# A change to a kernel

A Trainium2 kernel in raw Bass. Each change is traced through the code before it is run; then its result is given, and at the end why.

## The inputs

From the reference program:

~~~python
kernel_name = 'mk_flamingo_gated_d1_seqx_r8_a310d7'
~~~

The reference program's inputs, by name, type and shape:

~~~text
x: float32 [64, 64, 128]
ctx_1024: float32 [64, 64, 128]
g_xattn: float32 [1]
g_ffn: float32 [1]
L0_xattn_Wq: float32 [1024, 128]
L0_xattn_Wk: float32 [1024, 128]
L0_xattn_Wv: float32 [1024, 128]
L0_xattn_Wu: float32 [128, 1024]
L0_xattn_bu: float32 [128]
L0_xattn_qn_w: float32 [64]
L0_xattn_qn_b: float32 [64]
L0_xattn_kn_w: float32 [64]
L0_xattn_kn_b: float32 [64]
L0_ffn_Wg: float32 [128, 8]
L0_ffn_W1: float32 [8, 128, 512]
L0_ffn_b1: float32 [8, 512]
L0_ffn_W2: float32 [8, 512, 128]
L0_ffn_b2: float32 [8, 128]
L0_ffn_Ws1: float32 [128, 512]
L0_ffn_bs1: float32 [512]
L0_ffn_Ws2: float32 [512, 128]
L0_ffn_bs2: float32 [128]
~~~

## The kernel

This version passes the check below. Parts that the changes do not touch are left out, as marked.

~~~python
import concourse.bass as bass
from concourse import mybir
from contextlib import ExitStack
F32 = mybir.dt.float32
F32R = mybir.dt.float32r
BF16 = mybir.dt.bfloat16
I32 = mybir.dt.int32
U32 = mybir.dt.uint32
ALU = mybir.AluOpType
ACT = mybir.ActivationFunctionType
AX = mybir.AxisListType
P = 128
B, S, D = 64, 64, 128
HEADS, HD = 16, 64
INNER = HEADS * HD
TOKENS = B * S
TILES = TOKENS // P
PAIRS = HEADS // 2
E, FF = 8, 512
NX = E + 1
CH = FF // P
GT = 4
CK = 4
GROUPS = TILES // GT
GN = GT * P
EARLY = 5
ROW = D + 2
BT = 8
NB = TILES // BT
XD = 4
RT = 256
SUB = RT // P
REGION = TOKENS + RT
NT = 2 * TOKENS // RT + E - 1
# ... lines 35 to 38 left out
def flamingo_block(nc, x, xT, ctxT, g_xattn, g_ffn, wqT, wkT, wvT, wuT, bu, qn_w, qn_b, kn_w, kn_b,
                   wg, w1, b1, w2, b2, ws1, bs1, ws2, bs2, out):
    with ExitStack() as stack:
        def sb(name, shape, dt=F32):
            return stack.enter_context(nc.sbuf_tensor(name, shape, dt))
# ... lines 44 to 49 left out
        x_res = sb("x_res", [P, TILES, D])
# ... lines 51 to 57 left out
        wu_sb = sb("wu_sb", [P, PAIRS, D])
# ... lines 59 to 79 left out
        bu_b = sb("bu_b", [P, D])
        tgbu = sb("tgbu", [P, D])
# ... lines 82 to 94 left out
        w2_sb = sb("w2_sb", [P, NX, CH, D])
        bs1_sb = sb("bs1_sb", [P, CH])
        late = w_raw[:, :, :].rearrange("p a n -> p (a n)")
        b1_cols = sb("b1_cols", [P, E * CH])
        b2_all = sb("b2_all", [P, E, D])
        o = 0
        router = {}
        for name, width in (("gp", BT * E), ("ge", BT * E), ("tie", BT * E), ("rest", BT * E), ("oh", 2 * BT * E), ("rank", BT * E),
                            ("hit", 2 * BT * E), ("gm", BT), ("gs", BT), ("den", BT), ("top", BT), ("e1", BT), ("lead", BT)):
# ... lines 104 to 106 left out
        gp, ge, tie, rest, rank = (router[n].rearrange("p (j e) -> p j e", j=BT) for n in ("gp", "ge", "tie", "rest", "rank"))
        oh, hit = (router[n].rearrange("p (c j e) -> p c j e", c=2, j=BT) for n in ("oh", "hit"))
# ... lines 109 to 112 left out
        act = wide[:, :, :].rearrange("p (u a) n -> p u (a n)", u=2).rearrange("p u (c n) -> p u c n", c=CH)
        rows_all = sb("rows_all", [P, TILES, ROW])
        row_T = sb("row_T", [P, 2, P])
        lg_all = sb("lg_all", [P, TILES, E])
        bn6_2 = sb("bn6_2", [P, 6])
        mv_2 = sb("mv_2", [P, TILES, 2])
        ve_2 = sb("ve_2", [P, TILES])
        rstd_2 = sb("rstd_2", [P, TILES])
        picked = sb("picked", [P, BT + 1, E], BF16)
        base = sb("base", [P, NB + 1, E])
        slot = sb("slot", [P, NB, 2, BT], I32)
        wtok = sb("wtok", [P, TILES, 2])
# ... lines 125 to 127 left out
        tok_i = sb("tok_i", [P, TILES], I32)
        before = sb("before", [P, P], BF16)
        ones_b = sb("ones_b", [P, P], BF16)
        tgbs2 = sb("tgbs2", [P, D])
# ... lines 132 to 135 left out
        tile_n = sb("tile_n", [P, NT])
        past = sb("past", [P, NT, E])
        sched = sb("sched", [P, 4, NT])
        sched_i = sb("sched_i", [P, 2, NT], I32)
        cnt_i = sb("cnt_i", [P, E], I32)
        cnt_f = sb("cnt_f", [P, E])
        i32s = sb("i32s", [P, 256], I32)
        PADS = (E + SPARE) * SUB
        pad_i = sb("pad_i", [P, PADS], I32)
        assert o + E * SUB * ROW <= 3 * INNER
        pad = late[:, o:o + E * SUB * ROW].rearrange("p (e a n) -> p e a n", e=E, a=SUB)
        SPARE_AT = TILES // 2
        spare_tiles = slice(SPARE_AT, SPARE_AT + SPARE * SUB)
        pad_s = rows_all[:, spare_tiles, :]
# ... lines 150 to 155 stand in the diff
        third_parts = spare_hi[:, 4 * FF:4 * FF + 2 * GN].rearrange("p (u n) -> p u n", u=2)
        homes = [(late, u) for u in range(3)]
        homes += [(xc_in[:, :, :, :].rearrange("p a b n -> p (a b n)"), u) for u in range(2)]
        homes += [(rows_all[:, :, :].rearrange("p t n -> p (t n)"), u) for u in range(GROUPS - 5)]
        y_in = [a[:, u * 2 * GN:(u + 1) * 2 * GN].rearrange("p (j c n) -> p j c n", j=GT, c=2) for a, u in homes]
        ps = [bank(f"ps{i}") for i in range(8)]
        const_in, wu_in, w2_in = sem("const_in"), sem("wu_in"), sem("w2_in")
        w1_in = halves("w1_in")
        w_in = [sem("wq_in"), sem("wk_in"), sem("wv_in")]
        x_first, x_in = sem("x_first"), sem("x_in")
# ... lines 166 to 186 left out
        f_t, f_hi, f_lo, h_done, act_ready, fy_done, f_x2 = (sem(n) for n in ("f_t", "f_hi", "f_lo", "h_done", "act_ready", "fy_done", "f_x2"))
        w1hi_ready = sem("w1hi_ready")
        ffw_ready, bias_in, gp_const, pad_zero, pad_ready, tok_back, run0 = (
            sem(n) for n in ("ffw_ready", "bias_in", "gp_const", "pad_zero", "pad_ready", "tok_back", "run0"))
        sc_step, cnt_ready, sched_ready, padded = sem("sc_step"), sem("cnt_ready"), sem("sched_ready"), sem("padded")
        r_in = [sem(f"r_in{k}") for k in range(4)]
        r_t, r_hi, r_lo, r_ix, r_w, r_h, r_act, r_y, r_yb = (
            sem(n) for n in ("r_t", "r_hi", "r_lo", "r_ix", "r_w", "r_h", "r_act", "r_y", "r_yb"))
        r_sent = [sem(f"r_sent{k}") for k in range(4)]
        o_in, o_a, o_b = [sem(f"o_in{g}") for g in range(GROUPS)], sem("o_a"), sem("o_b")
        o_w = sem("o_w")
        o_stored = sem("o_stored")
        routed = nc.dram_tensor("routed", [E * REGION + SPARE * RT, ROW], F32, kind="Internal").ap()
# ... lines 200 to 208 stand in the diff
                step(s)
        W1_PARTS = (slice(0, 176), slice(176, 352), slice(352, FF))
        W1_FIRST = 3
        W1_STEPS = range(W1_FIRST, W1_FIRST + NX * len(W1_PARTS))
        def w1_part(s):
            e, part = divmod(s - W1_FIRST, len(W1_PARTS))
            return e, W1_PARTS[part]
        def has(t):
            return 0 <= t < TILES
        def token_columns(t):
            at = t % CK * P
            return xc_in[:, t // CK % 2, :, at:at + P], 32 * (t // CK // 2 + 1)
        def eps_of(n, t):
            return eps_q[:, t % 4:t % 4 + 1] if n == 0 else eps[:, 1, 0:1]
        def batch_at(s, lag):
            b, at = divmod(s - lag, BT)
            return (b, at) if 0 <= b < NB - 1 else (None, 0)
        def r_slot(n):
            return n % 4, 16 * (n // 4 + 1)
        def parts(g):
            return third_parts if g == EARLY + 2 else g_parts[:, g % 2, :, :]
        def row_bank(n):
            return ps[7 - n % 2]
        def shared_banks(g):
            first = 2 * ((NT - 2) % 2) if g >= EARLY else 0
            return [ps[(first + c) % CH] for c in range(CH)]
        def result_bank(g):
            return ps[6 + (g - EARLY) % 2] if g >= EARLY else ps[6]
        def tile_of(a, t):
            return a[:, t, :] if isinstance(t, int) else a[:, bass.ds(t, 1), :].rearrange("p a d -> p (a d)")
        def col_of(a, t):
            return a[:, t:t + 1] if isinstance(t, int) else a[:, bass.ds(t, 1)]
        @block.sync
        def _(sp):
            first = TILES // 8
# ... lines 244 to 249 left out
            sp.dma_start(x_res[:, 0:first, :], x[:, 0:first, :]).then_inc(x_first, 16)
# ... lines 251 to 256 left out
            sp.dma_start(x_res[:, first:TILES, :], x[:, first:TILES, :]).then_inc(x_in, 16)
# ... lines 258 to 272 left out
            for s in range(TILES):
                c, at = divmod(s, CK)
                if at == 0 and c + 2 < TILES // CK:
# ... lines 276 to 283 left out
            sp.dma_start(b1_cols[:, :], b1).then_inc(bias_in, 16)
            sp.dma_start(b2_all[:, :, :].rearrange("p e n -> p (e n)"), b2.rearrange("(a e) n -> a (e n)", a=1).partition_broadcast(P).rearrange("p a n -> p (a n)")).then_inc(bias_in, 16)
            sp.wait_ge(cnt_ready, 1)
            for e in range(E):
                count = sp.value_load(cnt_i[0:1, e:e + 1], min_val=0, max_val=TOKENS)
                sp.dma_start(routed[bass.ds(count + e * REGION, RT), :].rearrange("(p a) n -> p a n", p=P), pad[:, e, :, :]).then_inc(padded, 16)
            sp.wait_ge(sched_ready, 1)
            sp.wait_ge(padded, 16 * (E + 1))
            sp.wait_ge(f_sent, 16 * 2 * TILES)
            for n in range(NT):
                b4, landed = r_slot(n)
                row = sp.value_load(sched_i[0:1, 1, n:n + 1], min_val=0, max_val=E * REGION + (SPARE - 1) * RT)
# ... lines 296 to 298 left out
                sp.dma_start(xs_in[:, b4, :, :], routed[bass.ds(row, RT), :].rearrange("(p a) n -> p a n", p=P)).then_inc(r_in[b4], 16)
            for k in range(4):
                sp.wait_ge(r_sent[k], 16 * SUB * len(range(k, NT, 4)))
            res_v = results[0:2 * TOKENS, :].rearrange("(p t c) d -> p t c d", p=P, c=2)
            for g in range(GROUPS):
                sp.dma_start(y_in[g], res_v[:, GT * g:GT * g + GT, :, :]).then_inc(o_in[g], 16)
            for g in range(GROUPS):
                sp.wait_ge(o_b, g + 1)
                sp.dma_start(out[:, GT * g:GT * (g + 1), :], x_res[:, GT * g:GT * (g + 1), :]).then_inc(o_stored, 16)
            sp.wait_ge(o_stored, 16 * GROUPS)
        @block.scalar
        def _(sc):
# ... lines 311 to 342 left out
            def log_variance(n, t):
                if has(t):
# ... lines 345 to 347 left out
                    nc.scalar.activation(ln_var[:, n, :], ss[:, n, :], ACT.Ln, bias=eps_of(n, t)).then_inc(ln_done[n], 1)
# ... lines 349 to 354 left out
            def transposed(n, j, t):
                if has(t):
# ... lines 357 to 361 left out
                    nc.scalar.activation(qk_T[:, n, 4 * j:4 * j + 4, :].rearrange("p a n -> p (a n)"), ps[6 + j][:, :],
                                         ACT.Identity, bias=lnw[:, 2 * n + 1:2 * n + 2], scale=lnw[:, 2 * n:2 * n + 1]).then_inc(T_ready[n][j], 1)
# ... lines 364 to 380 left out
                    nc.scalar.activation(prob_T[:, 4 * j:4 * j + 4, :].rearrange("p a n -> p (a n)"), ps[6 + j][:, :],
                                         ACT.Copy).then_inc(pt_ready[j], 1)
            def outputs(b, t):
                if has(t):
                    sc.wait_ge(o_done[b], t + 1)
                    if t >= 1:
                        sc.wait_ge(y_done, t)
                    nc.scalar.activation(o_T[:, :, b, :], ps[6 + b][:, :].rearrange("p (a n) -> p a n", a=PAIRS), ACT.Copy).then_inc(o_ready[b], 1)
            def expert_weights(s):
                if s in W1_STEPS:
# ... lines 391 to 400 stand in the diff
                    nc.scalar.activation(act[:, g % 2, c, :], shared_banks(g)[c][:, :], ACT.Silu, bias=bs1_sb[:, c:c + 1]).then_inc(act_ready, 1)
            def row_features(t):
                if has(t):
                    sc.wait_ge(nt_done, t + 1)
                    if t >= 2:
                        sc.wait_ge(lg_done, t - 1)
                    nc.scalar.activation(row_T[:, t % 2, :], ps[6][:, 0:P], ACT.Copy).then_inc(rT_ready, 1)
            def expert_exponentials(b):
                sc.wait_ge(f_sub, b + 1)
                nc.scalar.activation(ge, gp, ACT.Exp).then_inc(f_exp, 1)
            def second_exponentials(b):
                sc.wait_ge(f_top, b + 1)
                nc.scalar.activation(e1, top, ACT.Exp).then_inc(f_e1, 1)
            def route(s, lag):
# ... lines 415 to 421 stand in the diff
                if 2 <= g < EARLY + 2:
                    sc.wait_ge(h_done, CH * (g - 1))
                nc.scalar.activation(parts(g)[:, 0, :], ps[4][:, :], ACT.Copy).then_inc(f_hi, 1)
            def step(s):
                square(1, 1, s + 1)
                transposed(1, 0, s)
                square(1, 0, s + 1)
                transposed(1, 1, s)
                values(1, s)
# ... lines 431 to 443 left out
                route(s, ROUTE_LAG)
# ... lines 445 to 457 left out
            shared_silu(0)
# ... lines 459 to 461 left out
            expert_exponentials(NB - 1)
            second_exponentials(NB - 1)
            for g in range(1, EARLY):
                shared_silu(g)
                hi_part(g + 2)
            for g in range(EARLY + 2, GROUPS):
                hi_part(g)
            def row_hi(n):
                sc.wait_ge(r_t, n + 1)
                if n >= 2:
# ... lines 472 to 495 stand in the diff
                    t = GT * g + j
                    nc.scalar.activation(y_in[g][:, j, 1, :], y_in[g][:, j, 1, :], ACT.Copy, scale=wtok[:, t, 1:2]).then_inc(o_w, 1)
# ... lines 498 to 505 stand in the diff
            nc.gpsimd.memset(ident[:, :], 0.0).then_inc(ones_ready, 1)
            gp_.wait_ge(ones_ready, 1)
            nc.gpsimd.affine_select(out=ident[:, :], in_=ident[:, :], compare_op=ALU.not_equal, fill=1.0,
                                    base=0, pattern=[[-1, P]], channel_multiplier=1).then_inc(ident_ready, 1)
            gp_.wait_ge(ident_ready, 1)
            nc.gpsimd.tensor_scalar(centre[:, :], ident[:, :], -1.0 / P, None, ALU.add).then_inc(centre_ready, 1)
            nc.gpsimd.memset(expo[:, :, :], -0.5).then_inc(expo_ready, 1)
            nc.gpsimd.memset(eps[:, :, :], LN_EPS).then_inc(expo_ready, 1)
            nc.gpsimd.iota(first_i[:, :], pattern=[[-1, E]], base=E, channel_multiplier=0).then_inc(expo_ready, 1)
            nc.gpsimd.iota(ebase_i[:, :], pattern=[[REGION, E]], base=0, channel_multiplier=0).then_inc(expo_ready, 1)
            nc.gpsimd.iota(tok_i[:, :], pattern=[[2, TILES]], base=0, channel_multiplier=2 * TILES).then_inc(expo_ready, 1)
            nc.gpsimd.iota(i32s[:, 0:NT], pattern=[[1, NT]], base=0, channel_multiplier=0).then_inc(expo_ready, 1)
# ... lines 518 to 521 left out
            gp_.wait_ge(expo_ready, 10)
            nc.gpsimd.tensor_copy(first_e[:, :], first_i[:, :]).then_inc(gp_const, 1)
            nc.gpsimd.tensor_copy(base[:, 0, :], ebase_i[:, :]).then_inc(gp_const, 1)
            nc.gpsimd.tensor_copy(rows_all[:, :, D], tok_i[:, :]).then_inc(gp_const, 1)
            nc.gpsimd.tensor_copy(tile_n[:, :], i32s[:, 0:NT]).then_inc(gp_const, 1)
# ... lines 527 to 529 left out
            def second_rstd(t):
                if has(t):
                    gp_.wait_ge(mv2_ready, t + 1)
                    nc.gpsimd.tensor_tensor(ve_2[:, t:t + 1], mv_2[:, t, 1:2], eps[:, 0, 0:1], ALU.add).then_inc(ve2_ready, 1)
                    gp_.wait_ge(ve2_ready, t + 1)
                    nc.gpsimd.tensor_tensor(rstd_2[:, t:t + 1], ve_2[:, t:t + 1], expo[:, 0, 0:1], ALU.pow).then_inc(rstd2_ready, 1)
            def token_eps(t):
                if has(t):
                    gp_.wait_ge(mv_ready, t + 1)
                    if t >= 4:
                        gp_.wait_ge(rstd_ready[0], t - 3)
                    nc.gpsimd.tensor_scalar(eps_of(0, t), mv[:, t % 4, 1:2], LN_EPS, LN_EPS, ALU.add, ALU.mult).then_inc(epsq_ready, 1)
            def split_tokens(t):
                gp_.wait_ge(xhi_ready, t + 1)
# ... lines 544 to 548 left out
            def variance(n, t):
                if has(t):
                    gp_.wait_ge(ss_ready[n], t + 1)
                    if n == 0:
                        gp_.wait_ge(epsq_ready, t + 1)
                    nc.gpsimd.tensor_scalar(var_eps[:, n, :], ss[:, n, :], eps_of(n, t), None, ALU.add).then_inc(nw_step[n], 1)
            def newton_step(n, t):
                if has(t):
                    gp_.wait_ge(root_ready[n], t + 1)
                    nc.gpsimd.tensor_tensor(newton[:, n, :], root[:, n, :], root[:, n, :], ALU.mult).then_inc(nw_step[n], 1)
                    gp_.wait_ge(nw_step[n], 4 * t + 2)
                    nc.gpsimd.tensor_tensor(newton[:, n, :], newton[:, n, :], var_eps[:, n, :], ALU.mult).then_inc(nw_step[n], 1)
                    gp_.wait_ge(nw_step[n], 4 * t + 3)
                    nc.gpsimd.tensor_scalar(newton[:, n, :], newton[:, n, :], -0.5, 1.5, ALU.mult, ALU.add).then_inc(nw_step[n], 1)
                    gp_.wait_ge(nw_step[n], 4 * t + 4)
                    if t >= 1:
                        gp_.wait_ge(n_ready[n][0], t)
                        gp_.wait_ge(n_ready[n][1], t)
                    nc.gpsimd.tensor_tensor(rstd[:, n, :], root[:, n, :], newton[:, n, :], ALU.mult).then_inc(rstd_ready[n], 1)
            def normalise_rows(t):
                if has(t):
                    gp_.wait_ge(rinv_ready, t + 1)
                    pv = prob[:, :, :, :].rearrange("p a b n -> p (a b) n")
                    nc.gpsimd.tensor_tensor(pv, pv, rinv[:, :].unsqueeze(2).to_broadcast([P, 2 * PAIRS, S]), ALU.mult).then_inc(p_ready, 1)
            def output_bias(t):
                if has(t):
                    gp_.wait_ge(tgbu_ready, 1)
                    gp_.wait_ge(bn_done, t + 1)
                    nc.gpsimd.tensor_tensor(x_res[:, t, :], x_res[:, t, :], tgbu[:, :], ALU.add).then_inc(xp_ready, 1)
            def expert_weights(s):
                if s in W1_STEPS:
# ... lines 580 to 591 stand in the diff
            for j in range(2):
                gp_.wait_ge(w_hi_ready, 5 + j)
                nc.gpsimd.tensor_tensor(w_lo[:, 2, j * 512:(j + 1) * 512], w_raw[:, 2, j * 512:(j + 1) * 512],
                                        w_hi[:, 2, j * 512:(j + 1) * 512].bitcast(F32), ALU.subtract).then_inc(wv_ready, 1)
            def clear(a, index, at):
                nc.gpsimd.memset(a, 0.0).then_inc(pad_zero, 1)
                gp_.wait_ge(pad_zero, at)
                nc.gpsimd.tensor_copy(a[..., D], index).then_inc(pad_ready, 1)
            def padding(s):
                if s == PADS_AT:
                    gp_.wait_ge(run0, 1)
                    clear(pad, pad_i[:, 0:E * SUB].rearrange("p (e a) -> p e a", e=E), 1)
                if s == SPARES_AT:
                    gp_.wait_ge(gp_const, 6)
                    clear(pad_s, pad_i[:, E * SUB:PADS], 2)
                if s == SPARES_DONE_AT:
# ... lines 608 to 618 stand in the diff
                low_part(s + 3)
                second_rstd(s - 3)
                variance(0, s + 1)
                newton_step(0, s + 1)
                if s == LAST:
                    scatter(LAST + 1 - SCATTER_LAG)
                normalise_rows(s - 1)
            steps(step)
            after_steps = TILES + 1 - SCATTER_LAG
            output_bias(LAST - 1)
            second_rstd(LAST - 2)
            scatter(after_steps)
            normalise_rows(LAST)
            output_bias(LAST)
            scatter(after_steps + 1)
            second_rstd(LAST - 1)
# ... lines 635 to 646 stand in the diff
                gp_.wait_ge(r_yb, n + 1)
                for a in range(SUB):
                    gp_.indirect_dma_start(out=results[:, :], out_offset=bass.IndirectOffsetOnAxis(ap=xs_ix[:, b4, a:a + 1], axis=0),
                                           in_=yb[:, b4, a, :], in_offset=None).then_inc(r_sent[b4], 16)
        @block.vector
        def _(ve):
            heads = HEADS // 2
            def by_head(a):
                return a.rearrange("p (h d) -> p h d", d=HD)
            def less_mean(n, j, source):
# ... lines 657 to 659 left out
            def weight_rest(n, j, value):
                at = slice(j * 512, (j + 1) * 512)
                ve.wait_ge(w_centred, value)
                ve.wait_ge(w_hi_ready, value)
                nc.vector.tensor_tensor(w_lo[:, n, at], w_raw[:, n, at], w_hi[:, n, at].bitcast(F32), ALU.subtract).then_inc(w_ready, 1)
            def query_sums(j):
                ve.wait_ge(wc_done, j + 1)
                nc.vector.tensor_reduce(w_mean[:, 0, j * heads:(j + 1) * heads], by_head(ps[j][:, :]), AX.X, ALU.add).then_inc(w_step, 1)
            ve.wait_ge(w_in[1], 16)
            nc.vector.tensor_reduce(w_mean[:, 1, :], by_head(w_raw[:, 1, :]), AX.X, ALU.add).then_inc(w_step, 1)
# ... lines 670 to 682 left out
            def token_statistics(t):
                if has(t):
                    if t == 0:
                        ve.wait_ge(x_first, 16)
                    if t == TILES // 8:
# ... lines 688 to 695 left out
            def residual(t):
                if has(t):
                    ve.wait_ge(y_done, t + 1)
                    ve.wait_ge(xp_ready, t + 1)
                    nc.vector.scalar_tensor_tensor(x_res[:, t, :], ps[7][:, 0:D], tg[:, 0:1], x_res[:, t, :], ALU.mult, ALU.add).then_inc(y_read, 1)
# ... lines 701 to 708 left out
            def sum_squares(n, t):
                if has(t):
# ... lines 711 to 714 left out
                    nc.vector.tensor_reduce(ss[:, n, :], sq[:, n, :].rearrange("p (h d) -> p h d", h=HEADS), AX.X, ALU.add).then_inc(ss_ready[n], 1)
# ... lines 716 to 724 left out
            def maximum(j, t):
                if has(t):
                    ve.wait_ge(s_done, t + 1)
                    nc.vector.tensor_reduce(mx[:, j, :], ps[4 + j][:, :].rearrange("p (a n) -> p a n", a=PAIRS), AX.X, ALU.max).then_inc(mx_ready[j], 1)
# ... lines 729 to 736 left out
            def row_sums(t):
                if has(t):
                    ve.wait_ge(exp_ready, t + 1)
                    nc.vector.tensor_reduce(sm[:, :], prob[:, :, :, :].rearrange("p a b n -> p (a b) n"), AX.X, ALU.add).then_inc(sum_ready, 1)
# ... lines 741 to 746 left out
            def normalise(t):
                if has(t):
# ... lines 749 to 751 left out
                    nc.vector.tensor_scalar(rows_all[:, t, 0:D], x_res[:, t, :], mv_2[:, t, 0:1], rstd_2[:, t:t + 1],
# ... lines 753 to 758 left out
            def after(ins):
                choice[0] += 1
                ins.then_inc(f_step, 1)
                ve.wait_ge(f_step, choice[0])
            def by_expert(a):
                return a.unsqueeze(2).to_broadcast([P, BT, E])
            first_of = first_e[:, :].unsqueeze(1).to_broadcast([P, BT, E])
            def less_highest(b):
                ve.wait_ge(lg_ready, BT * (b + 1))
                lg = lg_all[:, BT * b:BT * b + BT, :]
                after(nc.vector.tensor_reduce(gm, lg, AX.X, ALU.max))
# ... lines 770 to 786 stand in the diff
            def take_ranks(b):
                ve.wait_ge(f_rank, b + 1)
                nc.vector.tensor_tensor(rank, ps[5][:, E:E + BT * E].rearrange("p (j e) -> p j e", j=BT),
                                        base[:, b, :].unsqueeze(1).to_broadcast([P, BT, E]), ALU.add).then_inc(f_taken, 1)
                nc.vector.tensor_tensor(base[:, b + 1, :], ps[5][:, E + BT * E:2 * E + BT * E], base[:, b, :], ALU.add).then_inc(f_taken, 1)
            def place(b):
                ve.wait_ge(f_taken, 2 * b + 2)
                after(nc.vector.tensor_tensor(hit, oh, rank.unsqueeze(1).to_broadcast([P, 2, BT, E]), ALU.mult))
                with nc.allow_low_precision("slots are whole numbers"):
                    nc.vector.tensor_reduce(slot[:, b, :, :], hit, AX.X, ALU.add).then_inc(f_slot, 1)
            def denominators(b):
                ve.wait_ge(f_exp, b + 1)
                after(nc.vector.tensor_reduce(gs, ge, AX.X, ALU.add))
                after(nc.vector.tensor_scalar(den, gs, TOPK_EPS, 1.0, ALU.mult, ALU.add))
                ve.wait_ge(f_e1, b + 1)
                after(nc.vector.tensor_tensor(den, den, e1, ALU.add))
            def weigh(b):
                tiles = slice(BT * b, BT * b + BT)
                after(nc.vector.reciprocal(den, den))
                after(nc.vector.tensor_scalar(wtok[:, tiles, 0], den, tg[:, 1:2], None, ALU.mult))
                after(nc.vector.tensor_tensor(wtok[:, tiles, 1], wtok[:, tiles, 0], e1, ALU.mult))
            def route(s, lag):
                b, at = batch_at(s, lag)
                if b is None:
# ... lines 811 to 826 stand in the diff
                    take_ranks(b)
            def lo_part(g):
                ve.wait_ge(f_hi, g + 1)
                nc.vector.tensor_tensor(parts(g)[:, 1, :], ps[4][:, :], parts(g)[:, 0, :].bitcast(F32), ALU.subtract).then_inc(f_lo, 1)
            ve.wait_ge(tanh_ready, 1)
            ve.wait_ge(const_in, 10 * 16)
            nc.vector.tensor_scalar(tgbu[:, :], bu_b[:, :], tg[:, 0:1], None, ALU.mult).then_inc(tgbu_ready, 1)
            def clear_picked():
                ve.wait_ge(w_ready, 4)
                ve.wait_ge(w_hi_ready, 6)
                ve.wait_ge(wv_ready, 2)
                nc.vector.memset(picked[:, BT, :], 0.0).then_inc(run0, 1)
                ve.wait_ge(run0, 1)
                ve.wait_ge(gp_const, 6)
            def step(s):
                if s == 6:
                    clear_picked()
                sum_squares(0, s + 1)
                scale(1, 0, s)
                row_sums(s - 1)
                row_inverses(s - 1)
                residual(s - 2)
                scale(0, 0, s + 1)
                sum_squares(1, s + 1)
                scale(0, 1, s + 1)
# ... lines 852 to 857 stand in the diff
                scale(1, 1, s + 1)
                less_maximum_of(0, s)
                route_ranks(s, ROUTE_LAG)
                keep_logits(s - 4)
                route(s, ROUTE_LAG)
            steps(step)
            normalise(LAST - 2)
            row_sums(LAST)
            row_inverses(LAST)
            lo_part(0)
            keep_logits(LAST - 3)
            residual(LAST - 1)
            second_statistics(LAST - 1)
            lo_part(1)
            nc.vector.tensor_scalar(tg01[:, :], tg[:, 1:2], SHARED, None, ALU.mult).then_inc(run0, 1)
            ve.wait_ge(run0, 2)
            nc.vector.tensor_scalar(tgbs2[:, :], tgbs2[:, :], tg01[:, 0:1], None, ALU.mult).then_inc(run0, 1)
            normalise(LAST - 1)
            residual(LAST)
            second_statistics(LAST)
            keep_logits(LAST - 2)
            normalise(LAST)
            keep_logits(LAST - 1)
            keep_logits(LAST)
            ve.wait_ge(run0, 3)
            def shared_out(g):
                ve.wait_ge(fy_done, g + 1)
                xg = x_res[:, GT * g:GT * g + GT, :].rearrange("p j d -> p (j d)")
                if g >= EARLY:
                    ve.wait_ge(x_biased, g - EARLY + 1)
                    nc.vector.scalar_tensor_tensor(xg, result_bank(g)[:, :], tg01[:, 0:1], xg, ALU.mult, ALU.add).then_inc(f_x2, 1)
                    return
                if g >= 2:
                    ve.wait_ge(f_x2, 2 * (g - 1))
                nc.vector.scalar_tensor_tensor(y8[:, g % 2, :], result_bank(g)[:, :], tg01[:, 0:1], xg, ALU.mult, ALU.add).then_inc(f_x2, 1)
                ve.wait_ge(f_x2, 2 * g + 1)
                nc.vector.tensor_tensor(xg.rearrange("p (j d) -> p j d", j=GT), y8[:, g % 2, :].rearrange("p (j d) -> p j d", j=GT),
                                        tgbs2[:, :].unsqueeze(1).to_broadcast([P, GT, D]), ALU.add).then_inc(f_x2, 1)
            def shared_bias(g):
# ... lines 897 to 904 stand in the diff
            place(NB - 1)
            shared_out(0)
            denominators(NB - 1)
            weigh(NB - 1)
            lo_part(3)
            shared_out(1)
            lo_part(4)
            chain = [0]
            def link(ins):
# ... lines 914 to 917 left out
            ve.wait_ge(f_taken, 2 * NB)
            link(nc.vector.tensor_tensor(cnt, base[:, NB, :], base[:, 0, :], ALU.subtract))
# ... lines 920 to 923 left out
            link(nc.vector.tensor_reduce(nt[:, :], big[:, :, :], AX.X, ALU.add))
# ... lines 925 to 930 left out
            link(nc.vector.tensor_tensor(past[:, :, :], tile_n[:, :].unsqueeze(2).to_broadcast([P, NT, E]),
                                         cum[:, src, :].unsqueeze(1).to_broadcast([P, NT, E]), ALU.is_ge))
            link(nc.vector.tensor_reduce(sched[:, 0, :], past[:, :, :], AX.X, ALU.add))
            link(nc.vector.tensor_tensor(past[:, :, :], past[:, :, :], nt[:, :].unsqueeze(1).to_broadcast([P, NT, E]), ALU.mult))
            link(nc.vector.tensor_reduce(sched[:, 1, :], past[:, :, :], AX.X, ALU.add))
# ... lines 936 to 941 left out
            nc.vector.tensor_copy(sched_i[:, :, :], sched[:, 0:2, :]).then_inc(sched_ready, 1)
            for g in range(2, EARLY - 1):
# ... lines 944 to 948 left out
            def row_index(n):
                b4, landed = r_slot(n)
                ve.wait_ge(r_in[b4], landed)
                if n >= 4:
                    ve.wait_ge(r_sent[b4], 16 * SUB * (n // 4))
                nc.vector.scalar_tensor_tensor(xs_ix[:, b4, :], xs_in[:, b4, :, D + 1], sched[:, 3, n:n + 1], xs_in[:, b4, :, D],
                                               ALU.not_equal, ALU.add).then_inc(r_ix, 1)
            def row_weights(n):
                expert = ve.value_load(sched_i[0:1, 0, n:n + 1], min_val=0, max_val=E - 1)
                if n >= 2:
# ... lines 959 to 964 stand in the diff
            shared_out(EARLY - 1)
            for g in range(EARLY + 2, GROUPS):
                lo_part(g)
            row_lo(0)
            row_lo(1)
            for n in range(NT):
                b4, _ = r_slot(n)
                expert = experts[n % 2]
                if n + 2 < NT:
                    experts[n % 2] = row_weights(n + 2)
                    row_lo(n + 2)
                if 1 <= n <= GROUPS - EARLY:
                    shared_bias(EARLY + n - 1)
                row_index(n)
                ve.wait_ge(r_y, n + 1)
                nc.vector.tensor_tensor(yb[:, b4, :, :], ps[4 + n % 2][:, 0:SUB * D].rearrange("p (a n) -> p a n", a=SUB),
                                        b2_all[:, bass.ds(expert, 1), :].to_broadcast([P, SUB, D]), ALU.add).then_inc(r_yb, 1)
# ... lines 982 to 991 left out
            shared_out(EARLY)
# ... lines 993 to 995 left out
            shared_out(EARLY + 1)
            combine(3)
            combine(4)
            shared_out(EARLY + 2)
            ve.wait_ge(f_x2, GROUPS + EARLY)
            for g in range(EARLY, GROUPS):
                combine(g)
        @block.tensor
        def _(pe):
# ... lines 1005 to 1027 left out
            def project_v(j, t):
                if has(t):
                    if t == 0:
                        pe.wait_ge(wv_ready, 1 + j)
                    elif j == 1 and has(t - 5):
                        pe.wait_ge(lg_ready, t - 4)
                        b, at = batch_at(t - 1, ROUTE_LAG)
                        if b is not None and at == RANKS_AT:
# ... lines 1036 to 1073 left out
            def attend(t):
                if has(t):
                    for j in range(2):
                        pe.wait_ge(pt_ready[j], t + 1)
                    for p in range(PAIRS):
                        at = p % 2 * (PAIRS // 2) + p // 2
                        for h in range(2):
                            for b in range(2):
                                rows = slice(b * S, (b + 1) * S)
                                q = (h ^ (p % 2)) * S
                                last = nc.tensor.matmul(ps[6 + b][h * HD:(h + 1) * HD, p * S:(p + 1) * S],
                                                        v_sb[rows, t % 2, (2 * p + h) * HD:(2 * p + h + 1) * HD],
                                                        prob_T[rows, at, q:q + S], start=True, stop=True)
                                if p == PAIRS - 1 and h == 1:
                                    last.then_inc(o_done[b], 1)
            def project_out(t):
                if has(t):
# ... lines 1091 to 1096 left out
                    for p in range(PAIRS):
                        last = nc.tensor.matmul(ps[7][:, 0:D], o_T[:, p, :, :].rearrange("p b n -> p (b n)"), wu_sb[:, p, :],
                                                start=(p == 0), stop=(p == PAIRS - 1))
                    last.then_inc(y_done, 1)
            def transpose_normed(t):
                if has(t):
                    if has(t + 4):
                        pe.wait_ge(qT_ready[0], t + 5)
                    elif t == LAST - 2:
                        pe.wait_ge(rT_ready, t)
                        pe.wait_ge(kT_ready[0], TILES)
                    else:
                        pe.wait_ge(rT_ready, t)
                        pe.wait_ge(o_ready[0], min(t + 3, TILES))
                    pe.wait_ge(norm_ready, t + 1)
                    nc.tensor.transpose(ps[6][:, 0:P], rows_all[:, t, 0:D], ident[:, :]).then_inc(nt_done, 1)
# ... lines 1113 to 1122 left out
            def ranks(b):
                pe.wait_ge(f_cnt, b + 1)
                flat = picked[:, :, :].rearrange("p j e -> p (j e)")
                nc.tensor.matmul(ps[5][:, E:E + (BT + 1) * E], before[:, :], flat, start=True, stop=False)
                for k in range(1, BT + 1):
                    last = nc.tensor.matmul(ps[5][:, E + k * E:E + (BT + 1) * E], ones_b[:, :], flat[:, 0:(BT + 1 - k) * E],
                                            start=False, stop=(k == BT))
                last.then_inc(f_rank, 1)
            def route_ranks(s, lag):
                b, at = batch_at(s, lag)
                if b is not None and at == RANKS_AT:
                    ranks(b)
            def transpose_tokens(g):
                pe.wait_ge(norm_ready, GT * g + GT)
                if g == 0:
                    pe.wait_ge(sub_ready[0], TILES)
                else:
                    pe.wait_ge(f_lo, g)
                for j in range(GT):
                    last = nc.tensor.transpose(ps[4][:, j * P:(j + 1) * P], rows_all[:, GT * g + j, 0:D], ident[:, :])
                last.then_inc(f_t, 1)
            def shared_hidden(g, chunks=range(CH)):
# ... lines 1145 to 1149 left out
                for c in chunks:
                    fs = slice(c * P, (c + 1) * P)
                    if g == EARLY:
                        pe.wait_ge(r_act, CH * (NT - 1 if c < 2 else NT))
                    elif g > 0:
                        pe.wait_ge(act_ready, CH * (g - 1) + c + 1)
# ... lines 1156 to 1158 left out
                    nc.tensor.matmul(h, w1_lo[:, E, fs], hi, start=False, stop=True).then_inc(h_done, 1)
            def shared_result(g):
                pe.wait_ge(act_ready, CH * (g + 1))
                if g >= EARLY + 2:
                    pe.wait_ge(f_x2, 2 * EARLY + g - 2 - EARLY + 1)
                elif g >= EARLY:
                    pe.wait_ge(r_lo, NT)
                elif g >= 1:
                    pe.wait_ge(f_x2, 2 * g - 1)
                else:
                    pe.wait_ge(o_ready[0], TILES)
                for j in range(GT):
                    for c in range(CH):
                        last = nc.tensor.matmul(result_bank(g)[:, j * D:(j + 1) * D], act[:, g % 2, c, j * P:(j + 1) * P], w2_sb[:, E, c, :],
                                                start=(c == 0), stop=(c == CH - 1))
                last.then_inc(fy_done, 1)
# ... lines 1175 to 1193 left out
            def step(s):
# ... lines 1195 to 1203 left out
                route_ranks(s, ROUTE_LAG)
# ... lines 1205 to 1225 left out
            shared_hidden(0, range(2, CH))
# ... lines 1227 to 1233 left out
            shared_hidden(1, range(2, CH))
            logits(LAST)
            shared_result(0)
            for g in range(1, EARLY):
                transpose_tokens(g + 2)
                if g == 1:
                    ranks(NB - 1)
                if g + 1 < EARLY:
                    shared_hidden(g + 1)
                shared_result(g)
            for g in range(EARLY + 2, GROUPS):
                transpose_tokens(g)
            pe.wait_ge(sched_ready, 1)
            def row_transpose(n):
                b4, landed = r_slot(n)
                pe.wait_ge(r_in[b4], landed)
                if n >= 2:
                    pe.wait_ge(r_lo, n - 1)
                elif n == 1:
                    pe.wait_ge(f_x2, 2 * EARLY - 1)
                for a in range(SUB):
                    last_ = nc.tensor.transpose(row_bank(n)[:, a * P:(a + 1) * P], xs_in[:, b4, a, 0:D], ident[:, :])
# ... lines 1256 to 1262 stand in the diff
                    h = ps[2 * (n % 2) + c // 2][:, (c % 2) * RT:(c % 2 + 1) * RT]
                    w_hi_c, w_lo_c = (w1_now[:, n % 2, u, c * P:(c + 1) * P] for u in range(2))
                    nc.tensor.matmul(h, w_hi_c, xs_hi[:, n % 2, :], start=True, stop=False)
                    nc.tensor.matmul(h, w_hi_c, xs_lo[:, n % 2, :], start=False, stop=False)
                    last_ = nc.tensor.matmul(h, w_lo_c, xs_hi[:, n % 2, :], start=False, stop=True)
                    if c % 2 == 1:
                        last_.then_inc(r_h, 1)
            def row_out(n):
                expert = pe.value_load(sched_i[0:1, 0, n:n + 1], min_val=0, max_val=E - 1)
                pe.wait_ge(r_act, CH * (n + 1))
                if n >= 2:
                    pe.wait_ge(r_yb, n - 1)
                elif n == 0:
                    pe.wait_ge(f_lo, GROUPS)
                w2e = w2_sb[:, bass.ds(expert, 1), :, :].rearrange("p a c n -> p (a c) n")
                for a in range(SUB):
                    for c in range(CH):
                        last_ = nc.tensor.matmul(ps[4 + n % 2][:, a * D:(a + 1) * D], hT[:, n % 2, c, a * P:(a + 1) * P], w2e[:, c, :],
                                                 start=(c == 0), stop=(c == CH - 1))
                last_.then_inc(r_y, 1)
            row_transpose(0)
# ... lines 1284 to 1293 stand in the diff
            shared_hidden(EARLY, range(2, CH))
            for g in range(EARLY, GROUPS):
                if g + 1 < GROUPS:
                    shared_hidden(g + 1)
                shared_result(g)
_INS = ['x', 'x', 'ctx_1024', 'g_xattn', 'g_ffn', 'L0_xattn_Wq', 'L0_xattn_Wk', 'L0_xattn_Wv', 'L0_xattn_Wu', 'L0_xattn_bu',
        'L0_xattn_qn_w', 'L0_xattn_qn_b', 'L0_xattn_kn_w', 'L0_xattn_kn_b', 'L0_ffn_Wg', 'L0_ffn_W1', 'L0_ffn_b1',
        'L0_ffn_W2', 'L0_ffn_b2', 'L0_ffn_Ws1', 'L0_ffn_bs1', 'L0_ffn_Ws2', 'L0_ffn_bs2']
_TRANSPOSED = ('L0_xattn_Wq', 'L0_xattn_Wk', 'L0_xattn_Wv', 'L0_xattn_Wu')
_BY_FEATURE = (1, 2)
_BY_HIDDEN_UNIT = ('L0_ffn_bs1', 'L0_ffn_b1')
def kernel(**inputs):
# ... lines 1306 to 1310 left out
    for k, name in enumerate(_INS):
        a = np.asarray(inputs[name])
        if k == 0:
            a = a.reshape(TILES, P, D).transpose(1, 0, 2)
        if k in _BY_FEATURE:
            a = a.reshape(TOKENS, D).T
# ... lines 1317 to 1323 left out
    args.append(nc.dram_tensor("out_x", [P, TILES, D], F32, kind="ExternalOutput").ap())
    flamingo_block(nc, *args)
    r = run_bass_kernel_spmd(nc, [arrays], core_ids=[0])
    return np.ascontiguousarray(r.results[0]["out_x"].transpose(1, 0, 2)).reshape(B, S, D)
~~~

## The check

Each version is built for the chip and then run in the instruction-level simulator with its race detector on. The run must end, and the outputs must be finite and agree with the reference within bounds. A version can fail by a data race, a semaphore race, a deadlock, NaN or inf, wrong values, a read of memory that it has not written, or a refusal by the build. The simulator fills memory that was never written with NaN and refuses most reads of bytes that still belong to an earlier tile.

## Change 1, to the kernel above

~~~diff
--- before.py
+++ after.py
@@ -150,6 +150,7 @@
         xs_in = v_sb[:, :, :].rearrange("p a n -> p (a n)")[:, 0:4 * SUB * ROW].rearrange("p (k a n) -> p k a n", k=4, a=SUB)
         xs_hi, xs_lo = (spare_lo[:, 4 * GN + 2 * RT * u:4 * GN + 2 * RT * (u + 1)].rearrange("p (k n) -> p k n", k=2) for u in range(2))
         xs_ix = sb("xs_ix", [P, 4, SUB], I32)
+        b_now = sb("b_now", [P, 4, CH])
         w1_now = spare_hi[:, 0:4 * FF].rearrange("p (k u n) -> p k u n", k=2, u=2)
         hT = qk_T[:, :, :, :].rearrange("p a b n -> p (a b n)")[:, 0:2 * CH * RT].rearrange("p (u c n) -> p u c n", u=2, c=CH)
         yb = o_T[:, :, :, :].rearrange("p a b n -> p (a b n)")[:, 0:4 * SUB * D].rearrange("p (k a n) -> p k a n", k=4, a=SUB)
@@ -200,9 +201,9 @@
         results = nc.dram_tensor("results", [2 * TOKENS + 2 * PADS * P, D], F32, kind="Internal").ap()
         block = stack.enter_context(nc.Block())
         LAST = TILES - 1
-        SCATTER_LAG = 15
+        SCATTER_LAG = 16
         ROUTE_LAG = 11
-        RANKS_AT = 2
+        RANKS_AT = 3
         PADS_AT, SPARES_AT, SPARES_SENT_AT, SPARES_DONE_AT = 7, 8, 9, 15
         def steps(step):
             for s in range(-5, TILES):
@@ -391,10 +392,10 @@
                     e, cols = w1_part(s)
                     sc.wait_ge(w1_in[e % 2], 16 * (e // 2 + 1))
                     nc.scalar.activation(w1_hi[:, e, cols], w1_raw[:, e % 2, cols], ACT.Copy).then_inc(w1hi_ready, 1)
-            def shared_silu(g):
+            def shared_silu(g, chunks=range(CH)):
                 if g == 0:
                     sc.wait_ge(w2_in, 3 * 16)
-                for c in range(CH):
+                for c in chunks:
                     sc.wait_ge(h_done, CH * g + c + 1)
                     if g >= 2:
                         sc.wait_ge(fy_done, g - 1)
@@ -415,7 +416,7 @@
                 b, at = batch_at(s, lag)
                 if b is not None and at == 0:
                     expert_exponentials(b)
-                if b is not None and at == 1:
+                if b is not None and at == 2:
                     second_exponentials(b)
             def hi_part(g):
                 sc.wait_ge(f_t, g + 1)
@@ -472,24 +473,23 @@
                     sc.wait_ge(r_h, 2 * (n - 1))
                 nc.scalar.activation(xs_hi[:, n % 2, :], row_bank(n)[:, 0:RT], ACT.Copy).then_inc(r_hi, 1)
             def row_silu(n):
-                expert = sc.value_load(sched_i[0:1, 0, n:n + 1], min_val=0, max_val=E - 1)
                 if n >= 2:
                     sc.wait_ge(r_y, n - 1)
                 for c in range(CH):
                     if c % 2 == 0:
                         sc.wait_ge(r_h, 2 * n + c // 2 + 1)
                     nc.scalar.activation(hT[:, n % 2, c, :], ps[2 * (n % 2) + c // 2][:, (c % 2) * RT:(c % 2 + 1) * RT], ACT.Silu,
-                                         bias=b1_cols[:, bass.ds(expert * CH + c, 1)]).then_inc(r_act, 1)
+                                         bias=b_now[:, n % 4, c:c + 1]).then_inc(r_act, 1)
             sc.wait_ge(sched_ready, 1)
             sc.wait_ge(bias_in, 32)
             row_hi(0)
             row_hi(1)
             row_silu(0)
             for n in range(NT):
+                if n + 2 < NT:
+                    row_hi(n + 2)
                 if n + 1 < NT:
                     row_silu(n + 1)
-                if n + 2 < NT:
-                    row_hi(n + 2)
             def second_expert(g):
                 sc.wait_ge(o_in[g], 16)
                 for j in range(GT):
@@ -498,8 +498,12 @@
             shared_silu(EARLY)
             shared_silu(EARLY + 1)
             second_expert(0)
-            shared_silu(EARLY + 2)
-            for g in range(1, GROUPS):
+            shared_silu(EARLY + 2, range(2))
+            second_expert(1)
+            shared_silu(EARLY + 2, range(2, 3))
+            second_expert(2)
+            shared_silu(EARLY + 2, range(3, CH))
+            for g in range(3, GROUPS):
                 second_expert(g)
         @block.gpsimd
         def _(gp_):
@@ -580,12 +584,12 @@
                     e, cols = w1_part(s)
                     gp_.wait_ge(w1hi_ready, s - W1_FIRST + 1)
                     nc.gpsimd.tensor_tensor(w1_lo[:, e, cols], w1_raw[:, e % 2, cols], w1_hi[:, e, cols].bitcast(F32), ALU.subtract).then_inc(ffw_ready, 1)
-            def scatter(t, choices=range(2)):
+            def scatter(t):
                 if has(t):
                     if t == SPARE_AT:
                         gp_.wait_ge(tok_back, 1)
                     gp_.wait_ge(f_slot, t // BT + 1)
-                    for c in choices:
+                    for c in range(2):
                         gp_.indirect_dma_start(out=routed[:, :], out_offset=bass.IndirectOffsetOnAxis(ap=slot[:, t // BT, c, t % BT:t % BT + 1], axis=0),
                                                in_=rows_all[:, t, :], in_offset=None).then_inc(f_sent, 16)
             split_tokens(0)
@@ -608,11 +612,10 @@
                     gp_.wait_ge(padded, 16)
                     nc.gpsimd.tensor_copy(rows_all[:, spare_tiles, D], tok_i[:, spare_tiles]).then_inc(tok_back, 1)
             def step(s):
-                scatter(s - SCATTER_LAG, range(1))
+                scatter(s - SCATTER_LAG)
                 variance(1, s)
                 newton_step(1, s)
                 output_bias(s - 2)
-                scatter(s - SCATTER_LAG, range(1, 2))
                 padding(s)
                 token_eps(s + 1)
                 expert_weights(s - 1)
@@ -635,12 +638,6 @@
             scatter(after_steps + 2)
             second_rstd(LAST)
             for t in range(after_steps + 3, TILES):
-                if t == TILES - 6:
-                    gp_.wait_ge(h_done, CH * 3 + 1)
-                if t == TILES - 4:
-                    gp_.wait_ge(h_done, CH * 4 + 1)
-                if t == TILES - 2:
-                    gp_.wait_ge(fy_done, 4)
                 scatter(t)
             for n in range(NT):
                 b4, _ = r_slot(n)
@@ -770,17 +767,19 @@
                 nc.vector.tensor_tensor(gp, lg, by_expert(gm), ALU.subtract).then_inc(f_sub, 1)
                 ve.wait_ge(f_sub, b + 1)
                 after(nc.vector.scalar_tensor_tensor(tie, gp, 0.0, first_of, ALU.is_equal, ALU.mult))
+            def first_of_highest(b):
+                after(nc.vector.tensor_reduce(rows_all[:, BT * b:BT * b + BT, D + 1], tie, AX.X, ALU.max))
             def first_choice(b):
                 first = rows_all[:, BT * b:BT * b + BT, D + 1]
-                after(nc.vector.tensor_reduce(first, tie, AX.X, ALU.max))
                 after(nc.vector.tensor_tensor(oh[:, 0, :, :], tie, by_expert(first), ALU.is_equal))
                 after(nc.vector.scalar_tensor_tensor(rest, oh[:, 0, :, :], -3.0e38, gp, ALU.mult, ALU.add))
             def highest_of_rest(b):
                 nc.vector.tensor_reduce(top, rest, AX.X, ALU.max).then_inc(f_top, 1)
                 ve.wait_ge(f_top, b + 1)
+            def ties_of_rest(b):
                 after(nc.vector.tensor_tensor(tie, rest, by_expert(top), ALU.is_equal))
+            def second_choice(b):
                 after(nc.vector.tensor_tensor(tie, tie, first_of, ALU.mult))
-            def second_choice(b):
                 after(nc.vector.tensor_reduce(lead, tie, AX.X, ALU.max))
                 after(nc.vector.tensor_tensor(oh[:, 1, :, :], tie, by_expert(lead), ALU.is_equal))
                 nc.vector.tensor_tensor(picked[:, 0:BT, :], oh[:, 0, :, :], oh[:, 1, :, :], ALU.add).then_inc(f_cnt, 1)
@@ -811,16 +810,23 @@
                     return
                 if at == 0:
                     less_highest(b)
+                if at == 1:
                     first_choice(b)
-                if at == 1:
                     highest_of_rest(b)
+                if at == 2:
                     second_choice(b)
                 if at == RANKS_AT:
                     place(b)
-                if at == 3:
+                if at == 4:
                     denominators(b)
-                if at == 4:
+                if at == 5:
                     weigh(b)
+            def route_early(s, lag):
+                b, at = batch_at(s, lag)
+                if b is not None and at == 1:
+                    first_of_highest(b)
+                if b is not None and at == 2:
+                    ties_of_rest(b)
             def route_ranks(s, lag):
                 b, at = batch_at(s, lag)
                 if b is not None and at == RANKS_AT:
@@ -852,6 +858,7 @@
                 normalise(s - 3)
                 token_statistics(s + 3)
                 second_statistics(s - 2)
+                route_early(s, ROUTE_LAG)
                 maximum(1, s)
                 maximum(0, s)
                 less_maximum_of(1, s)
@@ -897,8 +904,10 @@
                 xg = x_res[:, GT * g:GT * g + GT, :]
                 nc.vector.tensor_tensor(xg, xg, tgbs2[:, :].unsqueeze(1).to_broadcast([P, GT, D]), ALU.add).then_inc(x_biased, 1)
             less_highest(NB - 1)
+            first_of_highest(NB - 1)
             first_choice(NB - 1)
             highest_of_rest(NB - 1)
+            ties_of_rest(NB - 1)
             second_choice(NB - 1)
             lo_part(2)
             take_ranks(NB - 1)
@@ -959,6 +968,7 @@
                     ve.wait_ge(r_h, 2 * (n - 1))
                 for u, w in enumerate((w1_hi, w1_lo)):
                     nc.vector.tensor_copy(w1_now[:, n % 2, u, :], w[:, bass.ds(expert, 1), :].rearrange("p a n -> p (a n)")).then_inc(r_w, 1)
+                nc.vector.tensor_copy(b_now[:, n % 4, :], b1_cols[:, bass.ds(expert * CH, CH)]).then_inc(r_w, 1)
                 return expert
             ve.wait_ge(bias_in, 32)
             experts = [row_weights(0), row_weights(1)]
@@ -1256,7 +1266,7 @@
                 last_.then_inc(r_t, 1)
             def row_hidden(n):
                 pe.wait_ge(r_lo, n + 1)
-                pe.wait_ge(r_w, 2 * n + 2)
+                pe.wait_ge(r_w, 3 * n + 3)
                 if n >= 2:
                     pe.wait_ge(r_act, CH * (n - 1))
                 for c in range(CH):
@@ -1284,10 +1294,10 @@
             row_transpose(1)
             row_hidden(0)
             for n in range(NT):
+                if n + 2 < NT:
+                    row_transpose(n + 2)
                 if n + 1 < NT:
                     row_hidden(n + 1)
-                if n + 2 < NT:
-                    row_transpose(n + 2)
                 if n + 1 == NT:
                     shared_hidden(EARLY, range(2))
                 row_out(n)
~~~

### Trace

1. The hunks in order:
 - `b_now` [P, 4, CH] is a new SBUF buffer.
 - `SCATTER_LAG` goes 15 to 16 and `RANKS_AT` 2 to 3.
 - `shared_silu` gains `chunks`. Scalar `second_exponentials` moves from `at == 1` to `at == 2`.
 - `row_silu` drops its register load and takes its bias from `b_now[:, n % 4, ...]`. `row_hi(n + 2)` moves ahead of `row_silu(n + 1)`.
 - The tail splits `shared_silu(EARLY + 2)` around `second_expert(1)` and `second_expert(2)`.
 - `scatter` issues both choices at once. Three gpsimd waits (`h_done` twice, `fy_done` once) go.
 - The router is cut into more functions, with `route_early` added; `denominators` moves to `at == 4` and `weigh` to `at == 5`.
 - `row_weights` writes `b_now` with a third `r_w` increment. `row_hidden` waits `3 * n + 3`.
 - The tensor loop puts `row_transpose(n + 2)` ahead of `row_hidden(n + 1)`.

2. `b_now`, write before read: is the bias there when Silu(n) reads it? Vector writes it with `.then_inc(r_w, 1)`, the third increment per tile. TensorE `row_hidden(n)` waits `r_w` at 3n+3: 3 for n=0, 60 for n=19, 117 for n=38 (NT = 39). Its matmuls raise `r_h`, and `row_silu(n)` waits `r_h` at 2n+1. The chain orders the write first. The source slice `expert * CH` to +4 ends at 32 = E*CH, and `bias_in` is awaited before `row_weights(0)`. A Vector copy from SBUF to SBUF is legal.

3. `b_now`, reuse: `row_weights(m)` overwrites slot m%4, last read by Silu(m-4). It waits `r_h` at 2(m-1), so `row_hidden(m-2)` has finished. That one waited `r_act` at CH*(m-3), which is Silu 0 to m-4. For m=4: `r_h` 6 means `row_hidden(2)`, which waited `r_act` 4, Silu(0). Ordered.

4. Can the reordered loops wait in a circle? At n=0 TensorE runs `row_transpose(2)`, needing `r_lo` 1, then `row_hidden(1)`, needing `r_lo` 2 and `r_w` 6; Vector supplies both before its loop. Scalar runs `row_hi(2)`, needing `r_t` 3 and `r_h` 2, both earlier on TensorE than `row_out(0)`, which needs only Silu(0). For a middle n: `row_hidden(n+1)` needs Silu(n-1), and the scalar `row_hi(n)` before it needs `row_transpose(n)` and `row_hidden(n-2)`, both behind. At n=38 neither early call runs. No cycle in the printed lines; lines 296 to 298, the load's slot waits, are left out.

5. Banks in that loop: `row_transpose(n+2)` writes ps[7-n%2] after `r_lo` n+1, when both readers of tile n are done. `xs_hi[n % 2]` is rewritten after `r_h` 2(n+1), when `row_hidden(n)` is done. Both hold.

6. Split shared Silu: chunks 0 to 3 stay in order, so `act_ready` keeps its count. `second_expert(1)` and `(2)` wait `o_in`, which depends on SP and on `r_sent`, not on shared groups. `o_w` keeps its group order, and the first three groups only get earlier. No new wait is circular.

7. Scatter: the removed waits named `h_done` and `fy_done`. The source rows and slots are still ordered by `f_slot` before each scatter, because the vector chain writes rows, then `D + 1`, then `slot`. Tiles: in-step t = s-16 reaches 15 at s=31; `scatter(LAST + 1 - SCATTER_LAG)` is tile 16; `after_steps` is 17, then 18, 19, then 20 to 31. All 32 occur once, so `f_sent` still reaches 16*64.

8. Router phases: is each phase inside the step range? `for s in range(-5, TILES)` ends at s=31. NB = 32/8 = 4, and `batch_at` admits b = 0, 1, 2 with s = 11 + 8b + at.
 - b=0: s=11 `less_highest`; 12 `first_of_highest`, `first_choice`, `highest_of_rest`; 13 `ties_of_rest`, `second_choice`; 14 `take_ranks`, `place`; 15 `denominators`; 16 `weigh`. All run.
 - b=1: 19 to 24. All run.
 - b=2: 27, 28, 29, 30, then `denominators(2)` at s=31, and `weigh(2)` at s=32. That step does not exist.
 Formerly `weigh` was `at == 4`, s=31, which fitted exactly.

9. Is `weigh(2)` called after the loop? The Vector text after `steps(step)` is printed up to the batch tail: normalise, row sums, `lo_part`, residual, `keep_logits`, then `less_highest(NB - 1)` through `denominators(NB - 1)` and `weigh(NB - 1)`. NB-1 is 3. No call with NB-2 appears. `denominators(3)` also overwrites `den`, so batch 2's sum is lost.

10. What does the missing call leave unwritten? `weigh(b)` writes `wtok[:, tiles, 0]` and `wtok[:, tiles, 1]` for tiles 8b to 8b+7. With b=2 absent, `wtok[:, 16:24, :]` has no printed writer. `wtok` is its own `sb("wtok", [P, TILES, 2])`, and no memset of it is printed. A reader is `second_expert(g)`: t = GT*g + j, so g=4 and 5 read tiles 16 to 23 as `scale=wtok[:, t, 1:2]`. Per the Trainium skill's ScalarE page, ACTIVATE multiplies its input by scale, so a NaN scale gives NaN in `y_in[4]` and `y_in[5]`. Nothing waits on `weigh` with its own semaphore except `after`, which counts calls in `choice[0]`, so no wait hangs on the omission.

11. Other router hazards: TensorE `ranks(b)` follows `RANKS_AT` and waits `f_cnt`, raised a step earlier on Vector. `project_v` checks the same constant at t-1; for b=2, ranks fall at s=30 and the check at t=31. `e1` is rewritten for the next batch only after `f_top`, later in Vector order than the previous batch's reads. These close.

12. Weighing: `b_now` and the loop swaps are ordered. The shifted `weigh` leaves batch 2 with no weights on every schedule. The run should proceed to the combine, where never-written `wtok` columns filled with NaN scale the second expert's rows for tiles 16 to 23 and reach `out`. The root is an unwritten read; since the simulator represents that memory as NaN, the expected symptom is NaN, with an explicit unwritten-read report as second choice.

Verdict before the run: it produces NaN or inf (chance of passing: 3 in 100).

### Result

The version read memory that it had not written, or went out of bounds.

~~~text
RuntimeError: Attempt to read data for sbuf tensor wtok (id: 61) accessed memory that's uninitialized
~~~

## Trying a fix

Steps 8 to 10 found this: the unwritten tensor `wtok` in the message is the one whose tiles 16 to 23 lose their writer when `at == 5` puts `weigh(2)` at step 32. A repair must supply that call after `steps(step)`, before `denominators(NB - 1)` overwrites `den`.

~~~diff
--- before.py
+++ after.py
@@ -869,4 +869,5 @@
                 route(s, ROUTE_LAG)
             steps(step)
+            weigh(NB - 2)
             normalise(LAST - 2)
             row_sums(LAST)
~~~

`den` and `e1` still hold batch 2 at the new call, since `denominators(3)` and `highest_of_rest(3)` come later on Vector. `weigh` waits only on its own steps, so no cycle arises, and `wtok` gets all 32 tiles. Batches 0, 1 and 3 keep their calls. The remaining risk is a fault hidden so far, in the reordered row loops, the removed scatter waits or left-out lines; it looks small. Chance of passing: 86 in 100.

The patched version passed the check.

The run confirms that batch 2's weights are now written in time; the patched version was not run on a chip. The patch cures the fault and gives up nothing of the change. The cause's bound, "before `denominators(NB - 1)`", is too loose: `highest_of_rest(NB - 1)` frees `e1` for rewriting earlier. Just before `less_highest(NB - 1)` would serve too. Nor must the call stand after `steps(step)`: `weigh` put back at `at == 4`, after `denominators`, would run it at s = 31, but that would give up this part of the change. The row loops and removed scatter waits were not tested alone.

## Why change 1 failed

The deciding rule is the check's: memory that was never written may not be read as a scale, as `wtok` is here. Before the change `weigh(2)` stood at `at == 4`, s = 31, the last step, so every batch but the last was weighed inside the loop.

A chip would be harmed (not run): the code leaves those weights as whatever SBUF held, and the Trainium skill's ScalarE page says ACTIVATE multiplies its input by scale.

The trace in hindsight. The trace's cause was right, but its forecast outcome was not: it expected NaN, and the run stopped at the read. Steps 8 to 10 decided it, by s = 32 and the missing call.

Step 12 is false in "scale the second expert's rows for tiles 16 to 23 and reach `out`". The simulator refused the read of `wtok`, so no NaN travelled to `out`; the report ranked "second choice" is what came. Step 10's "so a NaN scale gives NaN in `y_in[4]`" fails likewise.

Step 6 is false in "the first three groups only get earlier": `second_expert(0)` keeps its place; groups 1 and 2 move. It is also false in "not on shared groups": `r_sent` follows the work on the rows, in which `row_transpose(1)` waits `f_x2` at `2 * EARLY - 1`, raised by `shared_out(EARLY - 1)`. The Silus of groups 0 to EARLY - 1 stand before Scalar's row loop, so no circle comes from that wait.

Step 4 is false in "which needs only Silu(0)": `row_out(0)` also waits `f_lo` at GROUPS. The last printed `lo_part(g)` stands before Vector's row loop, so this adds no circle there. Step 4 also rests partly on left-out slot waits. The patched version, with the loop reorderings kept, met no fault in the simulator.

To carry over. When a pipeline phase moves to a later `at`, compute the last in-loop batch's step against the loop's final step, and look in the tail for any call pushed past it. If its output lies in an SBUF tensor of its own, as `wtok` is, and then has no writer and is read by Scalar or Vector, expect the simulator to refuse the read itself.
